# A change to a kernel

A Trainium2 kernel in Tile for eight cores. Each change is traced through the code before it is run; then its result is given, and at the end why.

## The inputs

From the reference program:

~~~python
kernel_name = 'mk_rec_standalone_d1_rec_r8_42b6b2'
_drawn_inputs = setup_float32
def setup_float32(seed: int=0):
    np.random.seed(seed)
    _w = jnp.asarray
    def _rec_inputs():
        import jax
        import jax.numpy as jnp
        _rk = jax.random.key(0)
        r_x = -0.000520686 + 1.00062 * jax.random.normal(jax.random.fold_in(_rk, 1), (2048, 32, 32), jnp.float32)
        return r_x
    r_x = _rec_inputs()
    def _L0_rec_setup():
        import jax, jax.numpy as jnp
        import numpy as np
        def _cin(x, Ws, bs):
            B, F, D = x.shape
            h = x
            directs = []
            n_layers = len(Ws)
            for i, (W, b) in enumerate(zip(Ws, bs)):
                O = W.shape[0]
                H = h.shape[1]
                z = jnp.einsum('bhd,bmd,ohm->bod', h, x, W.reshape(O, H, F))
                z = jax.nn.relu(z + b[None, :, None])
                if i < n_layers - 1:
                    half = O // 2
                    h, direct = (z[:, :half, :], z[:, half:, :])
                else:
                    direct = z
                directs.append(direct)
            out = jnp.concatenate(directs, axis=1)
            return jnp.sum(out, axis=-1)
        key = jax.random.key(0)
        ks = jax.random.split(key, 4)
        B, F, D = (256, 32, 32)
        x = jax.random.normal(ks[0], (B, F, D), dtype=jnp.float32)
        W0 = jax.random.normal(ks[1], (128, 32 * F), dtype=jnp.float32) * 0.05
        W1 = jax.random.normal(ks[2], (128, 64 * F), dtype=jnp.float32) * 0.05
        W2 = jax.random.normal(ks[3], (1, 64 * F), dtype=jnp.float32) * 0.05
        return {'x': x, 'W0': W0, 'b0': jnp.zeros((128,), jnp.float32), 'W1': W1, 'b1': jnp.zeros((128,), jnp.float32), 'W2': W2, 'b2': jnp.zeros((1,), jnp.float32)}
    _L0_rec_all = _L0_rec_setup()
    _L0_rec_in = {k: v for k, v in _L0_rec_all.items() if k in ('W0', 'b0', 'W1', 'b1', 'W2', 'b2')}
    del _L0_rec_all
    return {'r_x': r_x, 'L0_rec_W0': _L0_rec_in['W0'], 'L0_rec_b0': _L0_rec_in['b0'], 'L0_rec_W1': _L0_rec_in['W1'], 'L0_rec_b1': _L0_rec_in['b1'], 'L0_rec_W2': _L0_rec_in['W2'], 'L0_rec_b2': _L0_rec_in['b2']}
def setup_float32(seed=0):
    import zlib
    import numpy as np
    out = dict(_drawn_inputs(seed))
    spreads = {'L0_rec_b0': (0.0, 0.1), 'L0_rec_b1': (0.0, 0.1)}
    factors = {}
    for name, (base, spread) in spreads.items():
        noise = np.random.default_rng([zlib.crc32(name.encode()), seed]).standard_normal(out[name].shape)
        drawn = base * np.exp(spread * noise) if base else spread * noise
        out[name] = jnp.asarray(drawn.astype(out[name].dtype))
    for name, factor in factors.items():
        out[name] = (out[name] * factor).astype(out[name].dtype)
    return out
def setup_inputs():
    return {k: jnp.asarray(v).astype(jnp.bfloat16) for k, v in setup_float32(0).items()}
~~~

## The kernel

This version passes the check below.

~~~python
from contextlib import ExitStack
from concourse import bass, mybir
BF = mybir.dt.bfloat16
F32 = mybir.dt.float32
AF = mybir.ActivationFunctionType
OP = mybir.AluOpType
AX = mybir.AxisListType
def input_shard_spec():
    return {"r_x": (("core_a", "core_b", "hbm"), None, None)}
def view(ap, dims, offset=0):
    return bass.AP(ap.tensor, ap.offset + offset, dims)
def fview(ap, dims, offset=0):
    return bass.AP(ap.tensor, ap.offset + offset, [list(ap.ap[0])] + dims)
def kernel(tc, ins, outs):
    nc = tc.nc
    x, W0, b0, W1, b1, W2, b2 = (
        ins[k] for k in ("r_x", "L0_rec_W0", "L0_rec_b0", "L0_rec_W1", "L0_rec_b1", "L0_rec_W2", "L0_rec_b2")
    )
    out = outs[0]
    G, C, NS, S = 4, 4, 512, 16
    HV = [(0, 256), (256, 512)]
    NPA = 3
    NP3 = 12
    NQV = 4
    PARTS = [(0, 256), (256, 448), (448, 512)]
    with ExitStack() as es:
        cpool = es.enter_context(tc.tile_pool(name="const", bufs=1))
        dpool = es.enter_context(tc.tile_pool(name="dram", bufs=1, space=bass.MemoryType.DRAM))
        xpool = es.enter_context(tc.tile_pool(name="xt", bufs=8))
        apool = es.enter_context(tc.tile_pool(name="a", bufs=4))
        qpool = es.enter_context(tc.tile_pool(name="q", bufs=3))
        ppool = es.enter_context(tc.tile_pool(name="p", bufs=2))
        ppool3 = es.enter_context(tc.tile_pool(name="p3", bufs=2))
        hpool = es.enter_context(tc.tile_pool(name="h", bufs=2))
        psz = es.enter_context(tc.tile_pool(name="psz", bufs=2, space=bass.MemoryType.PSUM))
        psm = es.enter_context(tc.tile_pool(name="psm", bufs=4, space=bass.MemoryType.PSUM))
        es.enter_context(tc.manual_schedule())
        xst = cpool.tile([128, G, NS], BF, name="xst")
        w0n = cpool.tile([128, 32, 32], BF, name="w0n")
        w1n = cpool.tile([128, 64, 32], BF, name="w1n")
        w2p = cpool.tile([128, 128], BF, name="w2p")
        H1P = cpool.tile([128, C, NS], BF, name="h1p")
        bn = cpool.tile([128, 3], BF, name="bn")
        ident = cpool.tile([128, 128], BF, name="ident")
        i4 = cpool.tile([128, 32], BF, name="i4")
        selx = cpool.tile([128, 6, 128], BF, name="selx")
        sela = cpool.tile([128, 4, 128], BF, name="sela")
        selh = cpool.tile([128, 2, 128], BF, name="selh")
        bones = cpool.tile([128, 4], BF, name="bones")
        ones = cpool.tile([128, 128], BF, name="ones")
        bias = cpool.tile([128, 3], F32, name="bias")
        wx = cpool.tile([128, 5, 16, 8], BF, name="wx")
        w0T = cpool.tile([128, 5, 128], BF, name="w0T")
        w1T = cpool.tile([128, 4, 4, 128], BF, name="w1T")
        D = cpool.tile([128, S, NS], BF, name="D")
        ds = cpool.tile([128, G, 128], BF, name="ds")
        osb = cpool.tile([64, G - 1, 129], BF, name="osb")
        osb3 = cpool.tile([48, 129], BF, name="osb3")
        osb4 = cpool.tile([16, 129], BF, name="osb4")
        rmt = cpool.tile([128, G + 1, 128], BF, name="rmt")
        w2y = cpool.tile([128, 128], BF, name="w2y")
        bpad = cpool.tile([128, 129], BF, name="bpad")
        ysb = cpool.tile([64, NS], BF, name="ysb")
        u15 = cpool.tile([128, NS], BF, name="u15")
        xc0 = cpool.tile([128, NS], BF, name="xc0")
        warm = cpool.tile([128, 128], BF, name="warm")
        wa = cpool.tile([128, 2], BF, name="wa")
        nc.vector.memset(warm[:], 0.0)
        nc.vector.memset(wa[:, 0:1], 0.0)
        nc.vector.memset(xc0[32:64, :], 0.0)
        nc.vector.memset(xc0[64:128, :], 0.0)
        xg = x[0:192].rearrange("(b c) f d -> (c f) b d", c=C)
        w1r = W1[:, :].rearrange("o (h m) -> o h m", m=32)
        XS = [dpool.tile([128, NS], BF, name=f"xs{g}") for g in range(G)]
        XS01 = dpool.tile([32, NS], BF, name="xs01")
        def xscratch(g):
            nc.sync.dma_start(out=XS[g][:].rearrange("p (i d) -> p i d", d=32), in_=xg[:, 16 * g:16 * g + 16, :])
        def xscratch3(c):
            nc.sync.dma_start(out=XS[3][32 * c:32 * c + 32, :].rearrange("p (i d) -> p i d", d=32),
                              in_=x[192 + 16 * c:208 + 16 * c].rearrange("i f d -> f i d"))
        def xin(g):
            if g == 0:
                nc.sync.dma_start(out=xst[32:64, 0, :], in_=XS01[:])
                nc.sync.dma_start(out=xst[64:128, 0, :], in_=XS[0][64:128, :])
            else:
                nc.sync.dma_start(out=xst[:, g, :], in_=XS[g][:])
        nc.sync.dma_start(out=xc0[0:32, :].rearrange("p (i d) -> p i d", d=32), in_=xg[0:32, 0:16, :])
        nc.scalar.dma_start(out=w0n[:], in_=W0[:, :].rearrange("o (h m) -> o h m", m=32))
        nc.scalar.activation(wa[:, 1:2], wa[:, 0:1], AF.Relu)
        nc.scalar.dma_start(out=w1n[:, 0:32], in_=w1r[:, 0:32])
        nc.sync.dma_start(out=XS01[:].rearrange("p (i d) -> p i d", d=32), in_=xg[32:64, 0:16, :])
        nc.sync.dma_start(out=XS[0][64:128, :].rearrange("p (i d) -> p i d", d=32), in_=xg[64:128, 0:16, :])
        nc.sync.dma_start(out=w1n[:, 32:64], in_=w1r[:, 32:64])
        nc.gpsimd.memset(ident[:], 0.0)
        nc.gpsimd.affine_select(
            out=ident[:], in_=ident[:], pattern=[[-1, 128]], compare_op=OP.not_equal,
            fill=1.0, base=0, channel_multiplier=1,
        )
        with nc.allow_non_contiguous_dma(reason="bias columns"):
            nc.gpsimd.dma_start(out=bn[:, 0:1], in_=b0[:].rearrange("(o u) -> o u", u=1))
            nc.gpsimd.dma_start(out=bn[:, 1:2], in_=b1[:].rearrange("(o u) -> o u", u=1))
        nc.gpsimd.memset(w2p[:], 0.0)
        w2r = W2[:, :].rearrange("u (h m) -> (u h) m", m=32)
        nc.gpsimd.dma_start(out=w2p[0:64, 96:128], in_=w2r)
        wm = psz.tile([128, NS], F32, name="z0")
        for i in range(16):
            nc.tensor.matmul(wm[:, 0:128], lhsT=warm[:], rhs=warm[:], start=True, stop=True)
        with nc.allow_low_precision(reason="sums of one 1 and zeros"):
            nc.vector.tensor_reduce(out=i4[:], in_=ident[:].rearrange("p (c f) -> p f c", c=4), axis=AX.X, op=OP.add)
        for e in range(2):
            nc.vector.tensor_copy(selx[:, 4 + e, :].rearrange("p (a q j) -> p a q j", a=2, j=8),
                                  fview(i4[:], [[2, 2], [4, 8], [0, 8]], e))
        nc.vector.tensor_copy(selx[:, 0:4, :].rearrange("p k (r j) -> p k r j", j=8), fview(i4[:], [[1, 4], [0, 16], [4, 8]]))
        nc.vector.tensor_copy(sela[0:64].rearrange("p a (r j) -> p a r j", j=8),
                              fview(ident[0:64, :], [[16, 4], [1, 16], [0, 8]]))
        nc.vector.memset(sela[64:128], 0.0)
        nc.gpsimd.tensor_copy(selh[64:128].rearrange("p a (r j) -> p a r j", j=8),
                              fview(ident[64:128, :], [[32, 2], [1, 16], [0, 8]], 80))
        nc.vector.memset(ones[:], 1.0)
        XT, AT, Q, P, H, H1 = {}, {}, {}, {}, {}, {}
        def xload(s):
            g, c = divmod(s, C)
            src, off = (XS01[:], 0) if s == 1 else (XS[g][:], 32 * c * NS)
            XT[s] = xt = xpool.tile([128, 6, NS], BF, name="xt")
            nc.sync.dma_start(out=xt[:, 0:4, :].rearrange("p k n -> p (k n)"),
                              in_=view(src, [[0, 16], [4 * NS, 8], [1, 4 * NS]], off))
            for par in range(2):
                nc.sync.dma_start(out=xt[64 * par:64 * par + 64, 4:6, :].rearrange("p k n -> p (k n)"),
                                  in_=view(src, [[4 * NS, 8], [0, 8], [1, 2 * NS]], off + 2 * par * NS))
        nsel = []
        def xsel(n0, n1, plan):
            if 0 not in XT:
                XT[0] = xpool.tile([128, 6, NS], BF, name="xt")
            for t, e in plan:
                m = psz.tile([128, NS], F32, name="z1") if len(nsel) % 6 >= 4 else psm.tile([128, NS], F32, name="m")
                nsel.append(t)
                nc.tensor.matmul(m[:, 0:n1 - n0], lhsT=selx[:, t, :], rhs=xc0[:, n0:n1], start=True, stop=True)
                dst = XT[0][:, t, n0:n1]
                (nc.scalar.copy if e == "a" else nc.vector.tensor_copy)(dst, m[:, 0:n1 - n0])
        def q01(s, n0=0, n1=NS):
            xt, n = XT[s], n1 - n0
            if s not in Q:
                Q[s] = qpool.tile([128, 5, NS], BF, name="q")
            nc.vector.tensor_tensor(out=Q[s][:, 0:2, n0:n1], in0=fview(xt[:, 0, :], [[0, 2], [1, n]], n0),
                                    in1=xt[:, 4:6, n0:n1], op=OP.mult)
        def q23(s, e, n0=0, n1=NS):
            xt, q, n = XT[s], Q[s], n1 - n0
            e.tensor_tensor(out=q[:, 2:4, n0:n1], in0=xt[:, 1:3, n0:n1], in1=fview(xt[:, 5, :], [[0, 2], [1, n]], n0), op=OP.mult)
        def q4(s, e0, e1, n0=0, n1=NS):
            xt, q, cs = XT[s], Q[s], slice(n0, n1)
            e0.tensor_tensor(out=q[0:64, 4, cs], in0=xt[64:128, 2, cs], in1=xt[64:128, 4, cs], op=OP.mult)
            e1.tensor_tensor(out=q[64:128, 4, cs], in0=xt[64:128, 3, cs], in1=xt[64:128, 5, cs], op=OP.mult)
        def qpoolside(s):
            if s >= NQV:
                q23(s, nc.vector if s in (6, 10) else nc.gpsimd)
            q4(s, nc.gpsimd, nc.gpsimd)
        Z0 = {}
        def l0(s, n0=0, n1=NS):
            q = Q[s]
            Z0[s, n0] = z = psz.tile([128, NS], F32, name="z0")
            for t in range(5):
                nc.tensor.matmul(z[:, n0:n1], lhsT=w0T[:, t, :], rhs=q[:, t, n0:n1], start=(t == 0), stop=(t == 4))
        def l0h(s, n0=0, n1=NS):
            if s not in H:
                H[s] = hpool.tile([128, NS], BF, name="h")
            p = 128 if s == 0 else 64
            nc.scalar.activation(H[s][0:p, n0:n1], Z0[s, n0][0:p, n0:n1], AF.Relu, bias=bias[0:p, 0:1])
            if 0 < s < NPA:
                nc.scalar.activation(H[s][64:128, n0:n1], Z0[s, n0][0:64, n0:n1], AF.Relu, bias=bias[0:64, 0:1])
            if s >= NPA:
                hwrite(s)
                if s == 3:
                    xscratch(2)
                    aread(s)
                    xload(7)
                    return
                if s != 7 and s + (4 if s < 7 else 3) < S:
                    xload(s + (4 if s < 7 else 3))
                aread(s)
                if s > 3:
                    l0evac(s)
        def l0evac(s, n0=0, n1=NS):
            nc.scalar.activation(D[0:64, s, n0:n1], Z0[s, n0][64:128, n0:n1], AF.Relu, bias=bias[64:128, 0:1])
        def asel(s, n0=0, n1=NS, a0=0, a1=4, pool=None):
            if s not in AT:
                AT[s] = apool.tile([128, 4, NS], BF, name="at")
            for a in range(a0, a1):
                m = pool.tile([128, NS], F32, name="z1") if pool else psm.tile([128, NS], F32, name="m")
                nc.tensor.matmul(m[:, 0:n1 - n0], lhsT=sela[:, a, :], rhs=H[s][:, n0:n1], start=True, stop=True)
                nc.scalar.copy(AT[s][:, a, n0:n1], m[:, 0:n1 - n0])
        def asel2(s):
            AT[s] = apool.tile([128, 4, NS], BF, name="at")
            ms = [psm.tile([128, NS], F32, name="m") for a in range(4)]
            for a in range(4):
                w, h = (selh[64:128, a // 2], H[s][64:128]) if a % 2 else (sela[0:64, a], H[s][0:64])
                nc.tensor.matmul(ms[a][:], lhsT=w, rhs=h, start=True, stop=True)
                nc.scalar.copy(AT[s][:, a, :], ms[a][:])
        HS = {}
        def hwrite(s):
            HS[s] = hs = dpool.tile([16, 4, NS], BF, name=f"hs{s}")
            nc.sync.dma_start(out=hs[:].rearrange("h a n -> a h n"), in_=H[s][0:64, :])
        def aread(s):
            AT[s] = at = apool.tile([128, 4, NS], BF, name="at")
            nc.sync.dma_start(out=at[:].rearrange("p a n -> p (a n)"),
                              in_=view(HS[s][:], [[4 * NS, 16], [0, 8], [1, 4 * NS]]))
        def pprod(s, a, w, n0=0, n1=NS):
            xt, at = XT[s], AT[s]
            if s not in P:
                P[s] = ppool.tile([128, 4, 4, NS], BF, name="p")
            nc.vector.tensor_tensor(
                out=P[s][:, a:a + w, :, n0:n1], in0=fview(at[:, a, :], [[NS, w], [0, 4], [1, n1 - n0]], n0),
                in1=fview(xt[:, 0, :], [[0, w], [NS, 4], [1, n1 - n0]], n0), op=OP.mult)
        P3 = {}
        def pprod3(s):
            P3[s] = ppool3.tile([128, 4, NS], BF, name="p3")
            nc.gpsimd.tensor_tensor(out=P3[s][:], in0=fview(AT[s][:, 3, :], [[0, 4], [1, NS]]), in1=XT[s][:, 0:4, :], op=OP.mult)
        Z1, biased = {}, set()
        def l1bias(s, n0, n1, tag):
            biased.add((s, n0))
            Z1[s, n0] = psz.tile([128, NS], F32, name=tag)
            nc.tensor.matmul(Z1[s, n0][:, n0:n1], lhsT=bpad[:, 0:128], rhs=fview(ones[:], [[0, n1 - n0]]), start=True, stop=False)
        def l1(s, a0, a1, n0=0, n1=NS, tag="z1"):
            if (s, n0) not in Z1:
                Z1[s, n0] = psz.tile([128, NS], F32, name=tag)
            for a in range(a0, a1):
                for k in range(4):
                    nc.tensor.matmul(Z1[s, n0][:, n0:n1], lhsT=w1T[:, a, k, :], rhs=(P3[s][:, k, n0:n1] if a == 3 and s in P3 else P[s][:, a, k, n0:n1]),
                                     start=(a + k == 0 and (s, n0) not in biased), stop=(a + k == 6))
        def l1evac(s, n0=0, n1=NS):
            g, c = divmod(s, C)
            if g not in H1:
                H1[g] = H1P[64 * g:64 * g + 64] if g < 2 else hpool.tile([64, C, NS], BF, name="h1")[:]
            nc.scalar.activation(H1[g][:, c, n0:n1], Z1[s, n0][0:64, n0:n1], AF.Relu, bias=bias[0:64, 1:2])
            nc.scalar.activation(D[64:128, s, n0:n1], Z1[s, n0][64:128, n0:n1], AF.Relu, bias=bias[64:128, 1:2])
        T, U, ZT, R = {}, {}, {}, {}
        def tmm(gs, c1):
            for g in gs:
                T[g, c1] = psm.tile([128, NS], F32, name="m")
            for c in range(c1):
                for g in gs:
                    w = w2p[64:128, 0:32] if g == 1 else w2p[0:64, 96:128]
                    nc.tensor.matmul(T[g, c1][32 * c:32 * c + 32, :], lhsT=w, rhs=H1[g][:, c, :], start=True, stop=True)
        def umul(g, c0, c1, n0=0, n1=NS):
            if g not in U:
                U[g] = hpool.tile([128, NS], BF, name="u")
            p = slice(32 * c0, 32 * c1)
            nc.vector.tensor_tensor(out=U[g][p, n0:n1], in0=T[g, c1][p, n0:n1], in1=xst[p, g, n0:n1], op=OP.mult)
        def z2mm(g, c0, c1, k0=0, k1=4):
            nc_ = c1 - c0
            if (g, c0) not in ZT:
                ZT[g, c0] = psm.tile([128, NS], F32, name="m")
            p = slice(32 * c0, 32 * c1)
            for k in range(k0, k1):
                nc.tensor.matmul(ZT[g, c0][:, nc_ * k:nc_ * k + nc_], lhsT=U[g][p, 128 * k:128 * k + 128],
                                 rhs=bones[p, c0:c1], start=True, stop=True)
        def z2relu(g, c0, c1, k0=0, k1=4, eng="a"):
            nc_ = c1 - c0
            if (g, c0) not in R:
                R[g, c0] = hpool.tile([128, 16], F32, name="r")
            cs = slice(nc_ * k0, nc_ * k1)
            if eng == "a":
                nc.scalar.activation(R[g, c0][:, cs], ZT[g, c0][:, cs], AF.Relu, bias=bias[:, 2:3])
            else:
                nc.vector.tensor_scalar(out=R[g, c0][:, cs], in0=ZT[g, c0][:, cs], scalar1=bias[:, 2:3], scalar2=0.0,
                                        op0=OP.add, op1=OP.max)
        def z2mask(g, c0, c1):
            n = c1 - c0
            if g < 3:
                o = rmt[:, g, 0:64].rearrange("p (k b c) -> p k b c", b=4, c=4)
                i0 = fview(R[g, c0][:], [[4, 4], [0, 4], [1, 4]])
                i1 = fview(bones[:], [[0, 4], [1, 4], [0, 4]])
            else:
                o = rmt[:, g, 0:16 * n].rearrange("p (c k b) -> p c k b", c=n, b=4)
                i0 = fview(R[g, c0][:], [[1, n], [n, 4], [0, 4]])
                i1 = fview(bones[:], [[0, n], [0, 4], [1, 4]])
            nc.vector.tensor_tensor(out=o, in0=i0, in1=i1, op=OP.mult)
        E2 = {}
        def dredp(g, nch):
            d = D[:, g * C:g * C + nch, :].rearrange("p c (i d) -> p (c i) d", d=32)
            n = 16 * nch
            e1 = hpool.tile([128, 64, 16], F32, name="e1")
            nc.gpsimd.tensor_tensor(out=e1[:, 0:n], in0=d[:, :, 0:16], in1=d[:, :, 16:32], op=OP.add)
            E2[g] = e2 = hpool.tile([128, 64, 8], F32, name="e2")
            nc.gpsimd.tensor_tensor(out=e2[:, 0:n], in0=e1[:, 0:n, 0:8], in1=e1[:, 0:n, 8:16], op=OP.add)
        def dredv(g, nch):
            o = ds[:, g, 0:64].rearrange("p (i c) -> p c i", c=C) if g < 3 else ds[:, g, 0:64].rearrange("p (c i) -> p c i", c=C)
            with nc.allow_low_precision(reason="sums are rounded to the output dtype"):
                nc.vector.tensor_reduce(out=o[:, 0:nch, :], in_=E2[g][:, 0:16 * nch].rearrange("p (c i) d -> p c i d", c=nch),
                                        axis=AX.X, op=OP.add)
        ds15 = cpool.tile([128, 16], BF, name="ds15")
        def dlast(s, n0, n1, p=128):
            dst = ds[:, 3, 16 * s - 192:16 * s - 176] if s < 15 else ds15[0:p, n0 // 32:n1 // 32]
            with nc.allow_low_precision(reason="sums are rounded to the output dtype"):
                nc.vector.tensor_reduce(out=dst, in_=D[0:p, s, n0:n1].rearrange("p (i d) -> p i d", d=32), axis=AX.X, op=OP.add)
        def assemble(g, n, dst):
            po = psm.tile([128, NS], F32, name="m")
            nc.tensor.matmul(po[:, 128:129], lhsT=rmt[:, g, :], rhs=ones[:, 0:1], start=True, stop=True)
            nc.tensor.matmul(po[:, 0:128], lhsT=ds[:, g, :], rhs=ident[:], start=True, stop=True)
            nc.scalar.copy(dst, po[0:n, 0:129])
        def exchange(src, rows, n):
            every = cpool.tile([rows, 8, n], BF, name=f"every{rows}")
            with tc.collective(replica_groups=[list(range(8))], shared_outs=[every[:]], sems=1) as cc:
                (recv,) = cc.sems
                inc = cc.remote_dma_broadcast_einops(every[:], src, remote_sem=recv, repeat="R p f -> S p R f")
                cc.wait_inc(recv, inc, acquire=[every[:]])
            return every
        ov = out[:, :].rearrange("(r b) f -> b r f", r=8)
        wv = wx[:].rearrange("o t (a q) j -> o t a q j", a=2)
        def wcopy(e, dst, off):
            e.tensor_copy(dst, fview(w0n[:], [[33, 2], [128, 8], [4, 8]], off))
        def wsum(e, dst, e0, npar, b):
            e.tensor_tensor(
                out=dst, in0=fview(w0n[:], [[64, npar], [128, 8], [4, 8]], 32 * e0 + b),
                in1=fview(w0n[:], [[2, npar], [4, 8], [128, 8]], 32 * b + e0), op=OP.add)
        w1f = w1n[:].rearrange("o h m -> o (h m)")
        def w1trans(a0, a1):
            pw = psm.tile([128, 8, 128], BF, name="m")
            for i in range(4 * (a1 - a0)):
                a, k = a0 + i // 4, i % 4
                nc.tensor.transpose(pw[:, i, :], w1f[:, 512 * a + k:512 * a + 512:4], ident[:])
            return pw
        def w1copy(a, pw, i=0):
            nc.scalar.copy(w1T[:, a], pw[:, 4 * i:4 * i + 4, :])
        wsum(nc.gpsimd, wv[:, 3], 1, 2, 2)
        wcopy(nc.gpsimd, wv[:, 4], 66)
        nc.gpsimd.tensor_copy(bias[:, 0:2], bn[:, 0:2])
        nc.gpsimd.memset(bones[:], 0.0)
        for c in range(C):
            nc.gpsimd.memset(bones[32 * c:32 * c + 32, c:c + 1], 1.0)
        nc.gpsimd.memset(ds[:], 0.0)
        nc.gpsimd.memset(rmt[:], 0.0)
        xload(1)
        xload(2)
        xscratch(1)
        xload(3)
        for s in range(4, 7):
            xload(s)
        def w0trans():
            for t0, t1 in ((0, 3), (3, 5)):
                pw = psm.tile([128, 8, 128], BF, name="m")
                for t in range(t0, t1):
                    nc.tensor.transpose(pw[:, t, :], wx[:, t].rearrange("o r j -> o (r j)"), ident[:])
                nc.scalar.copy(w0T[:, t0:t1], pw[:, t0:t1, :])
        xsel(*HV[0], [(0, "v"), (4, "a"), (5, "a"), (1, "a")])
        wcopy(nc.vector, fview(wx[:], [[256, 2], [8, 8], [1, 8]]), 0)
        wsum(nc.vector, wv[:, 0, 1:2], 2, 1, 0)
        wsum(nc.vector, wv[:, 1], 1, 2, 0)
        wsum(nc.vector, wv[:, 2, 1:2], 3, 1, 1)
        xsel(*HV[0], [(2, "v"), (3, "a")])
        q01(0, *HV[0])
        q23(0, nc.vector, *HV[0])
        q4(0, nc.vector, nc.vector, *HV[0])
        xsel(*HV[1], [(4, "a")])
        w0trans()
        xsel(*HV[1], [(0, "v"), (5, "a"), (1, "a")])
        l0(0, *HV[0])
        l0h(0, *HV[0])
        q01(0, *HV[1])
        xsel(*HV[1], [(2, "v"), (3, "v")])
        pw1 = w1trans(0, 1)
        w1copy(0, pw1)
        q23(0, nc.vector, *HV[1])
        q4(0, nc.gpsimd, nc.gpsimd, *HV[1])
        pw1 = w1trans(1, 2)
        asel(0, *HV[0], 0, 2)
        asel(0, *HV[0], 2, 4, psz)
        w1copy(1, pw1)
        pw1 = w1trans(2, 4)
        w1copy(2, pw1)
        l0(0, *HV[1])
        l0h(0, *HV[1])
        w1copy(3, pw1, 1)
        for a in range(4):
            pprod(0, a, 1, *HV[0])
        l1(0, 0, 3, *HV[0])
        l0evac(0, *HV[0])
        asel(0, *HV[1], 0, 2)
        l1(0, 3, 4, *HV[0])
        asel(0, *HV[1], 2, 4)
        l0evac(0, *HV[1])
        nc.gpsimd.tensor_copy(xst[0:32, 0, :], xc0[0:32, :])
        q01(1)
        q23(1, nc.gpsimd)
        q4(1, nc.vector, nc.gpsimd)
        for a in range(4):
            pprod(0, a, 1, *HV[1])
        pw2 = psm.tile([128, NS], F32, name="m")
        nc.tensor.matmul(pw2[:, 0:128], lhsT=w2p[:], rhs=ident[:], start=True, stop=True)
        l0(1)
        nc.scalar.copy(w2y[:], pw2[:, 0:128])
        l0h(1)
        l1evac(0, *HV[0])
        l1(0, 0, 4, *HV[1])
        l0evac(1)
        asel2(1)
        q01(2)
        q23(2, nc.vector)
        q4(2, nc.gpsimd, nc.gpsimd)
        q01(3)
        q23(3, nc.vector)
        q4(3, nc.gpsimd, nc.gpsimd)
        l0(2)
        l0h(2)
        l0(3)
        l0h(3)
        pprod(1, 0, 1)
        l1(1, 0, 1)
        asel2(2)
        l0evac(2)
        l0evac(3)
        l1evac(0, *HV[1])
        for a in range(1, 4):
            pprod(1, a, 1)
        l1(1, 1, 2)
        q01(4)
        qpoolside(4)
        pprod(2, 0, 1)
        pprod(2, 1, 1)
        l1(1, 2, 4)
        l1evac(1)
        q01(5)
        qpoolside(5)
        l0(4)
        l0h(4)
        xin(0)
        pprod(2, 2, 1)
        pprod(2, 3, 1)
        l1(2, 0, 2)
        l0(5)
        l0h(5)
        l1(2, 2, 4)
        l1evac(2)
        nc.gpsimd.dma_start(out=w2p[64:128, 0:32], in_=w2r)
        nc.gpsimd.memset(bpad[:], 0.0)
        nc.gpsimd.memset(u15[64:128, :], 0.0)
        nc.gpsimd.dma_start(out=bpad[0:1, 0:128], in_=view(b1[:], [[128, 1], [1, 128]]))
        nc.gpsimd.dma_start(out=bpad[0:1, 128:129], in_=view(b2[:], [[1, 1], [1, 1]]))
        with nc.allow_non_contiguous_dma(reason="bias column"):
            nc.gpsimd.dma_start(out=bn[:, 2:3], in_=view(b2[:], [[0, 128], [1, 1]]))
        pprod(3, 0, 2)
        q01(6)
        qpoolside(6)
        pprod(3, 2, 2)
        q01(7)
        qpoolside(7)
        TMM, UMUL, DREDV = {8: [0, 1], 12: [2]}, {8: 0, 9: 1, 12: 2}, {5: 0, 10: 1, 13: 2}
        for s in range(3, S - 1):
            t = s + 1
            if s in (5, 8, 11):
                xin((s - 2) // 3)
            l1(s, 0, 1)
            if s in TMM:
                tmm(TMM[s], 4)
            if s == 11:
                assemble(0, 64, osb[:, 0, :])
                assemble(1, 64, osb[:, 1, :])
            l1(s, 1, 2)
            if s == 3:
                l0(6)
                l0h(6)
                xscratch3(0)
                xscratch3(1)
            elif s + 4 < S:
                l0(s + 4)
                l0h(s + 4)
                if s == 4:
                    xscratch3(2)
                    xscratch3(3)
            if t < S - 1:
                pprod(t, 0, 2)
            else:
                pprod(t, 0, 3, *PARTS[0])
            if s + 5 < S:
                q01(s + 5)
                qpoolside(s + 5)
            if s in UMUL:
                umul(UMUL[s], 0, 4)
            if s == 5:
                nc.vector.tensor_copy(bias[:, 2:3], bn[:, 2:3])
            if s in (4, 8, 12):
                dredp(s // 4 - 1, 4)
            if NP3 - 2 <= s < S - 2:
                pprod3(s + 2)
            if s - 1 in UMUL:
                z2mask(UMUL[s - 1], 0, 4)
            if s in DREDV:
                dredv(DREDV[s], 4)
            if s == S - 2:
                py = psm.tile([128, NS], F32, name="m")
                nc.tensor.matmul(py[:], lhsT=w2y[:], rhs=xst[:, 3, :], start=True, stop=True)
                nc.scalar.copy(ysb[:], py[0:64, :])
            if t < S - 1:
                pprod(t, 2, 2 if t < NP3 else 1)
            else:
                pprod(t, 0, 3, *PARTS[1])
                pprod(t, 0, 3, *PARTS[2])
                dlast(12, 0, NS)
                dlast(13, 0, NS)
            l1(s, 2, 4)
            l1evac(s)
            if s == 3:
                l0(7)
                l0h(7)
            if s in UMUL:
                z2mm(UMUL[s], 0, 4)
                z2relu(UMUL[s], 0, 4)
            if s == 13:
                assemble(2, 64, osb[:, 2, :])
                every = exchange(osb[:].rearrange("p g f -> p (g f)"), 64, 3 * 129)
                for q in range(3):
                    nc.sync.dma_start(out=ov[64 * q:64 * q + 64], in_=every[:, :, q * 129:(q + 1) * 129])
        s = S - 1
        z15 = psm.tile([128, NS], F32, name="m")
        H15 = hpool.tile([64, NS], BF, name="h15")
        def hidden(n0, n1):
            z = Z1[s, n0]
            if (s, n0) in biased:
                nc.vector.scalar_tensor_tensor(u15[0:64, n0:n1], z[0:64, n0:n1], 0.0, ysb[:, n0:n1], OP.max, OP.mult)
                return
            nc.vector.tensor_scalar(out=H15[:, n0:n1], in0=z[0:64, n0:n1], scalar1=bias[0:64, 1:2], scalar2=0.0,
                                    op0=OP.add, op1=OP.max)
            nc.vector.tensor_tensor(out=u15[0:64, n0:n1], in0=H15[:, n0:n1], in1=ysb[:, n0:n1], op=OP.mult)
        def direct(n0, n1):
            b = 0.0 if (s, n0) in biased else bias[64:128, 1:2]
            nc.scalar.activation(D[64:128, s, n0:n1], Z1[s, n0][64:128, n0:n1], AF.Relu, bias=b)
        def z2last(n0, n1):
            for k in range(n0 // 128, n1 // 128):
                nc.tensor.matmul(z15[:, k:k + 1], lhsT=ones[:], rhs=bpad[:, 128:129], start=True, stop=False)
                nc.tensor.matmul(z15[:, k:k + 1], lhsT=u15[:, 128 * k:128 * k + 128], rhs=ones[:, 0:1],
                                 start=False, stop=True)
        l1(s, 0, 2, *PARTS[0])
        tmm([3], 3)
        l1(s, 2, 4, *PARTS[0])
        umul(3, 0, 3)
        z2mm(3, 0, 3)
        z2relu(3, 0, 3)
        dlast(14, 0, NS)
        dlast(s, *PARTS[2], 64)
        z2mask(3, 0, 3)
        hidden(*PARTS[0])
        direct(*PARTS[0])
        l1bias(s, *PARTS[1], tag="z0")
        l1(s, 0, 2, *PARTS[1])
        assemble(3, 48, osb3[:])
        l1(s, 2, 4, *PARTS[1])
        dlast(s, *PARTS[0])
        hidden(*PARTS[1])
        l1bias(s, *PARTS[2], tag="z0")
        l1(s, 0, 4, *PARTS[2])
        direct(*PARTS[1])
        hidden(*PARTS[2])
        dlast(s, *PARTS[1])
        with nc.allow_low_precision(reason="sums are rounded to the output dtype"):
            for n in range(*PARTS[2], 32):
                nc.scalar.activation(D[64:128, s, n:n + 32], Z1[s, PARTS[2][0]][64:128, n:n + 32], AF.Relu,
                                     accum_out=ds15[64:128, n // 32:n // 32 + 1])
        every = exchange(osb3[:], 48, 129)
        nc.sync.dma_start(out=ov[192:240], in_=every[:])
        z2last(0, 512)
        nc.vector.scalar_tensor_tensor(rmt[:, 4, 0:16].rearrange("p (k b) -> p k b", b=4), fview(z15[:], [[1, 4], [0, 4]]),
                                       0.0, fview(bones[:], [[0, 4], [1, 4]]), OP.max, OP.mult)
        po = psm.tile([128, NS], F32, name="m")
        nc.tensor.matmul(po[0:16, 128:129], lhsT=rmt[:, 4, 0:16], rhs=ones[:, 0:1], start=True, stop=True)
        nc.tensor.matmul(po[0:16, 0:128], lhsT=ds15[:], rhs=ident[:], start=True, stop=True)
        nc.scalar.copy(osb4[:], po[0:16, 0:129])
        every = exchange(osb4[:], 16, 129)
        nc.sync.dma_start(out=ov[240:256], in_=every[:])
~~~

## The check

Each version is built for the chip and then run in the instruction-level simulator with its race detector on. The run must end, and the outputs must be finite and agree with the reference within bounds. A version can fail by a data race, a semaphore race, a deadlock, NaN or inf, wrong values, a read of memory that it has not written, or a refusal by the build. The simulator fills memory that was never written with NaN and refuses most reads of bytes that still belong to an earlier tile. Tile gives a tile its slot at its first write; tiles of one tag take their slots in the order in which the code first writes them, while other ready work may be reordered; a deadlock over slots is found when the kernel is built.

## Change 1, to the kernel above

~~~diff
--- before.py
+++ after.py
@@ -60,8 +60,10 @@
         rmt = cpool.tile([128, G + 1, 128], BF, name="rmt")
         w2y = cpool.tile([128, 128], BF, name="w2y")
         bpad = cpool.tile([128, 129], BF, name="bpad")
+        rowsel = cpool.tile([64, 31], BF, name="rowsel")
+        z2s = cpool.tile([16, 32], BF, name="z2s")
         ysb = cpool.tile([64, NS], BF, name="ysb")
-        u15 = cpool.tile([128, NS], BF, name="u15")
+        u15 = cpool.tile([64, NS], BF, name="u15")
         xc0 = cpool.tile([128, NS], BF, name="xc0")
         warm = cpool.tile([128, 128], BF, name="warm")
         wa = cpool.tile([128, 2], BF, name="wa")
@@ -292,11 +294,11 @@
             dst = ds[:, 3, 16 * s - 192:16 * s - 176] if s < 15 else ds15[0:p, n0 // 32:n1 // 32]
             with nc.allow_low_precision(reason="sums are rounded to the output dtype"):
                 nc.vector.tensor_reduce(out=dst, in_=D[0:p, s, n0:n1].rearrange("p (i d) -> p i d", d=32), axis=AX.X, op=OP.add)
-        def assemble(g, n, dst):
+        def assemble(g, n, dst, eng=None):
             po = psm.tile([128, NS], F32, name="m")
             nc.tensor.matmul(po[:, 128:129], lhsT=rmt[:, g, :], rhs=ones[:, 0:1], start=True, stop=True)
             nc.tensor.matmul(po[:, 0:128], lhsT=ds[:, g, :], rhs=ident[:], start=True, stop=True)
-            nc.scalar.copy(dst, po[0:n, 0:129])
+            (eng or nc.scalar.copy)(dst, po[0:n, 0:129])
         def exchange(src, rows, n):
             every = cpool.tile([rows, 8, n], BF, name=f"every{rows}")
             with tc.collective(replica_groups=[list(range(8))], shared_outs=[every[:]], sems=1) as cc:
@@ -432,7 +434,8 @@
         l1evac(2)
         nc.gpsimd.dma_start(out=w2p[64:128, 0:32], in_=w2r)
         nc.gpsimd.memset(bpad[:], 0.0)
-        nc.gpsimd.memset(u15[64:128, :], 0.0)
+        nc.gpsimd.memset(rowsel[:], 0.0)
+        nc.gpsimd.memset(rowsel[:, 15:16], 1.0)
         nc.gpsimd.dma_start(out=bpad[0:1, 0:128], in_=view(b1[:], [[128, 1], [1, 128]]))
         nc.gpsimd.dma_start(out=bpad[0:1, 128:129], in_=view(b2[:], [[1, 1], [1, 1]]))
         with nc.allow_non_contiguous_dma(reason="bias column"):
@@ -512,22 +515,32 @@
         s = S - 1
         z15 = psm.tile([128, NS], F32, name="m")
         H15 = hpool.tile([64, NS], BF, name="h15")
-        def hidden(n0, n1):
+        def hidden(n0, n1, half=None):
             z = Z1[s, n0]
             if (s, n0) in biased:
-                nc.vector.scalar_tensor_tensor(u15[0:64, n0:n1], z[0:64, n0:n1], 0.0, ysb[:, n0:n1], OP.max, OP.mult)
+                nc.vector.scalar_tensor_tensor(u15[:, n0:n1], z[0:64, n0:n1], 0.0, ysb[:, n0:n1], OP.max, OP.mult)
                 return
-            nc.vector.tensor_scalar(out=H15[:, n0:n1], in0=z[0:64, n0:n1], scalar1=bias[0:64, 1:2], scalar2=0.0,
-                                    op0=OP.add, op1=OP.max)
-            nc.vector.tensor_tensor(out=u15[0:64, n0:n1], in0=H15[:, n0:n1], in1=ysb[:, n0:n1], op=OP.mult)
+            if half != 1:
+                nc.vector.tensor_scalar(out=H15[:, n0:n1], in0=z[0:64, n0:n1], scalar1=bias[0:64, 1:2], scalar2=0.0,
+                                        op0=OP.add, op1=OP.max)
+            if half == 0:
+                return
+            nc.vector.tensor_tensor(out=u15[:, n0:n1], in0=H15[:, n0:n1], in1=ysb[:, n0:n1], op=OP.mult)
+        def seg(i):
+            z, n = Z1[s, PARTS[2][0]][64:128, :], 32 * i
+            o, acc = D[64:128, s, n:n + 32], ds15[64:128, i:i + 1]
+            with nc.allow_low_precision(reason="sums are rounded to the output dtype"):
+                if i == 15:
+                    nc.vector.tensor_scalar(out=o, in0=z[:, n:n + 32], scalar1=0.0, scalar2=0.0, op0=OP.max, op1=OP.add, accum_out=acc)
+                else:
+                    nc.scalar.activation(o, z[:, n:n + 32], AF.Relu, accum_out=acc)
         def direct(n0, n1):
             b = 0.0 if (s, n0) in biased else bias[64:128, 1:2]
             nc.scalar.activation(D[64:128, s, n0:n1], Z1[s, n0][64:128, n0:n1], AF.Relu, bias=b)
         def z2last(n0, n1):
-            for k in range(n0 // 128, n1 // 128):
-                nc.tensor.matmul(z15[:, k:k + 1], lhsT=ones[:], rhs=bpad[:, 128:129], start=True, stop=False)
-                nc.tensor.matmul(z15[:, k:k + 1], lhsT=u15[:, 128 * k:128 * k + 128], rhs=ones[:, 0:1],
-                                 start=False, stop=True)
+            for i in range(n0 // 32, n1 // 32):
+                nc.tensor.matmul(z15[0:16, 0:32], lhsT=rowsel[:, 15 - i:31 - i], rhs=u15[:, 32 * i:32 * i + 32],
+                                 start=(i == 0), stop=(i == 15))
         l1(s, 0, 2, *PARTS[0])
         tmm([3], 3)
         l1(s, 2, 4, *PARTS[0])
@@ -537,31 +550,29 @@
         dlast(14, 0, NS)
         dlast(s, *PARTS[2], 64)
         z2mask(3, 0, 3)
-        hidden(*PARTS[0])
+        hidden(*PARTS[0], 0)
         direct(*PARTS[0])
         l1bias(s, *PARTS[1], tag="z0")
         l1(s, 0, 2, *PARTS[1])
-        assemble(3, 48, osb3[:])
+        assemble(3, 48, osb3[:], nc.vector.tensor_copy)
+        hidden(*PARTS[0], 1)
+        dlast(s, *PARTS[0])
         l1(s, 2, 4, *PARTS[1])
-        dlast(s, *PARTS[0])
         hidden(*PARTS[1])
         l1bias(s, *PARTS[2], tag="z0")
         l1(s, 0, 4, *PARTS[2])
         direct(*PARTS[1])
         hidden(*PARTS[2])
+        seg(15)
+        seg(14)
         dlast(s, *PARTS[1])
-        with nc.allow_low_precision(reason="sums are rounded to the output dtype"):
-            for n in range(*PARTS[2], 32):
-                nc.scalar.activation(D[64:128, s, n:n + 32], Z1[s, PARTS[2][0]][64:128, n:n + 32], AF.Relu,
-                                     accum_out=ds15[64:128, n // 32:n // 32 + 1])
         every = exchange(osb3[:], 48, 129)
         nc.sync.dma_start(out=ov[192:240], in_=every[:])
         z2last(0, 512)
-        nc.vector.scalar_tensor_tensor(rmt[:, 4, 0:16].rearrange("p (k b) -> p k b", b=4), fview(z15[:], [[1, 4], [0, 4]]),
-                                       0.0, fview(bones[:], [[0, 4], [1, 4]]), OP.max, OP.mult)
+        with nc.allow_low_precision(reason="sums are rounded to the output dtype"):
+            nc.scalar.activation(z2s[:], z15[0:16, 0:32], AF.Relu, bias=bias[0:16, 2:3], accum_out=osb4[:, 128:129])
         po = psm.tile([128, NS], F32, name="m")
-        nc.tensor.matmul(po[0:16, 128:129], lhsT=rmt[:, 4, 0:16], rhs=ones[:, 0:1], start=True, stop=True)
         nc.tensor.matmul(po[0:16, 0:128], lhsT=ds15[:], rhs=ident[:], start=True, stop=True)
-        nc.scalar.copy(osb4[:], po[0:16, 0:129])
+        nc.scalar.copy(osb4[:, 0:128], po[0:16, 0:128])
         every = exchange(osb4[:], 16, 129)
         nc.sync.dma_start(out=ov[240:256], in_=every[:])
~~~

### Trace

1. The diff, in order.
 - New const tiles: `rowsel` [64,31] BF and `z2s` [16,32] BF. `u15` shrinks from 128 to 64 partitions.
 - `assemble` gains `eng`, which replaces the evacuating copy.
 - The memset of `u15[64:128]` goes; two Pool memsets of `rowsel` come in.
 - `hidden` gains `half`. New `seg(i)` handles columns 32i..32i+32 of the last part, with i=15 on Vector and i=14 on Scalar.
 - `z2last` becomes 16 matmuls into `z15[0:16, 0:32]`.
 - In the tail, `hidden` of PARTS[0] is split, `dlast(s, *PARTS[0])` moves ahead of the second `l1`, and the Scalar loop becomes `seg(15)`, `seg(14)`.
 - The masked `rmt[:, 4]` path goes; an activation with `accum_out=osb4[:, 128:129]` replaces it. `po` column 128 is no longer written.

2. Space. Do the new tiles fit?
 - Constants: 14592 through `h1p`, 24896 through `w1T`, 41280 with `D`, 48716 with the remaining larger single tiles, and 59036 with the three `every` tiles (6192+2064+2064). Small tiles (`bn`, `bones`, `bias`, `wa`, `ds15`) add about 160.
 - Pools: xt 8×6144=49152, a 16384, q 15360, p 32768, p3 8192, h tags 2×13376=26752; together 148608.
 - The sum is near 207800, plus about 128 new bytes, against about 208 KiB. About 5 KB remains, so it fits.

3. `rowsel` indices. `memset(rowsel[:, 15:16], 1.0)` leaves a single one at column 15.
 - i=0 uses `rowsel[:, 15:31]`: the one is at local column 0.
 - i=7 uses 8:24: local column 7.
 - i=15 uses 0:16: local column 15.
 Every slice has 16 columns inside the 31. Output row i is therefore the sum over 64 partitions of `u15[:, 32i:32i+32]`, and every other row receives zeros. Both memsets come long before the read, and Tile tracks their overlap. The operands `rowsel` and `u15` both start at partition 0 with K=64.

4. Accumulation flags. `start=(i == 0), stop=(i == 15)` opens one group in z15's bank. The Trainium skill's PSUM page says a first matmul clears the bits of the bank's quadrant and later ones add where the bit is set. All 16 matmuls write the same 16×32 area, so the first overwrites and the other 15 add. Does another group share that bank? `z15` has a psm slot to itself, and the following `po` is a different live tile. The group is clean.

5. Meaning of the new z2 result. Item i occupies columns 32i..32i+32 of `u15`, one per d. The reference takes relu(z+b) for each item and d, then sums d. The new activation computes `AF.Relu` over `z15[0:16, 0:32]` with `bias[0:16, 2:3]` and accumulates along the free dimension into `osb4[:, 128:129]`. That is the same quantity. `bias[:, 2:3]` is written at s == 5 from `bn[:, 2:3]`, many steps earlier, so dropping `bpad[:, 128:129]` loses no bias. `bpad[:, 0:128]`, still read by `l1bias`, keeps its memset and DMA.

6. Coverage of `osb4`. Column 128 comes from the accumulator; columns 0:128 come from `nc.scalar.copy(osb4[:, 0:128], po[0:16, 0:128])`. `po[0:16, 0:128]` is fully written by the matmul with `ds15`; column 128 of `po` is unwritten and unread. All 129 columns are written before the exchange.

7. Coverage of `ds15` [128,16], with a column per item.
 - `dlast(s, *PARTS[0])`: columns 0:8, all partitions.
 - `dlast(s, *PARTS[1])`: columns 8:14, all partitions.
 - `dlast(s, *PARTS[2], 64)`: columns 14:16, partitions 0:64.
 - `seg(14)`, `seg(15)`: columns 14 and 15, partitions 64:128.
 Nothing is left unwritten.

8. `seg(15)` on Vector: `tensor_scalar(op0=OP.max, op1=OP.add, scalar2=0.0, accum_out=acc)`. It reads one PSUM input, writes bf16 to SBUF, and the low-precision guard surrounds it. Is the accumulator a sum of relu values? If op1 is the folding op, it adds relu values; if op1 is elementwise, adding 0.0 changes nothing. The Trainium skill confirms that `tensor_scalar` can have an accumulator output but does not say which op folds it; the written add with 0.0 suits a sum. This is a residual doubt, not a demonstrated fault.

9. PSUM collision. `hidden(*PARTS[2])` and `seg(15)` on Vector and `seg(14)` on Scalar read the bank of `Z1[15, 448]`. The PSUM page makes two engines on one bank × quadrant an error, even for reads. Tile serializes same-bank access by two engines within a tensor, so `seg(14)` waits for `seg(15)`. No unordered pair remains.

10. Split `hidden`. With half=0 the `tensor_scalar` fills `H15[:, 0:256]` and returns; with half=1 only the product runs. At the second call `biased` holds (15,256), not (15,0), so the branch remains the H15 one. Columns 0:256 of `u15` are written there, 256:448 and 448:512 by the biased form. All 64 partitions × 512 columns precede `z2last`.

11. Deadlock. Vector order is now H15, copy of `po`, product, `dlast` P0, `hidden` P1. The copy waits for PE's `assemble(3)`, which follows `l1(s, 0, 2, *PARTS[1])`; those matmuls need `pprod` outputs issued earlier on Vector. `rmt[:, 3]` and `ds[:, 3]` also come from earlier Vector work. PE's later `l1(s, 2, 4, *PARTS[1])` needs nothing behind the copy. `dlast` P0 needs `direct` P0 on Scalar, which waits on `l1` P0 and on Vector's H15 `tensor_scalar` traced just before it. `seg(14)` on Scalar follows `direct` P1 and waits for Vector's `seg(15)`, which waits on `hidden` P2 and PE only. `dlast` P1 waits on `direct` P1, ahead of `seg(14)`. No cycle. First-write order of psm tiles (T3, ZT3, po, z15, po) is unchanged.

12. `osb3` is now written by `nc.vector.tensor_copy` from `po[0:48, 0:129]`, matching [48,129]; the copy precedes the exchange that reads it, and Tile orders the new producer.

13. Weighing. Shapes, coverage, flags and engine order all close. The riskiest new access is the Vector `tensor_scalar` with `accum_out` beside Scalar's read of the same bank; its order is closed by Tile's bank tracking, and its value by `op0=OP.max, op1=OP.add` with 0.0. The forecast is that the version passes.

Verdict before the run: it passes the check (chance of passing: 87 in 100).

### Result

The version passed the check.

## Why change 1 passed

A near version was refused by the build:

~~~text
ValueError: I-1273 (InstTensorCopy): ins[0], tensor 'm_1270', is in PSUM, which the Pool engine (nc.gpsimd) cannot read or write, and the compiler refuses it. Issue this instruction on nc.vector or nc.scalar, or give it a tensor in SBUF
~~~

From that version to this one (the hunks that bear on the fault; 4 others are left out):

~~~diff
--- before.py
+++ after.py
@@ -538,30 +551,28 @@
         dlast(s, *PARTS[2], 64)
         z2mask(3, 0, 3)
-        hidden(*PARTS[0])
+        hidden(*PARTS[0], 0)
+        direct(*PARTS[0])
         l1bias(s, *PARTS[1], tag="z0")
         l1(s, 0, 2, *PARTS[1])
-        assemble(3, 48, osb3[:])
-        direct(*PARTS[0])
+        assemble(3, 48, osb3[:], nc.vector.tensor_copy)
+        hidden(*PARTS[0], 1)
+        dlast(s, *PARTS[0])
         l1(s, 2, 4, *PARTS[1])
         hidden(*PARTS[1])
-        dlast(s, *PARTS[0])
         l1bias(s, *PARTS[2], tag="z0")
         l1(s, 0, 4, *PARTS[2])
         direct(*PARTS[1])
         hidden(*PARTS[2])
+        seg(15)
+        seg(14)
         dlast(s, *PARTS[1])
-        with nc.allow_low_precision(reason="sums are rounded to the output dtype"):
-            for n in range(*PARTS[2], 32):
-                nc.scalar.activation(D[64:128, s, n:n + 32], Z1[s, PARTS[2][0]][64:128, n:n + 32], AF.Relu,
-                                     accum_out=ds15[64:128, n // 32:n // 32 + 1])
         every = exchange(osb3[:], 48, 129)
         nc.sync.dma_start(out=ov[192:240], in_=every[:])
         z2last(0, 512)
-        nc.vector.scalar_tensor_tensor(rmt[:, 4, 0:16].rearrange("p (k b) -> p k b", b=4), fview(z15[:], [[1, 4], [0, 4]]),
-                                       0.0, fview(bones[:], [[0, 4], [1, 4]]), OP.max, OP.mult)
+        with nc.allow_low_precision(reason="sums are rounded to the output dtype"):
+            nc.scalar.activation(z2s[:], z15[0:16, 0:32], AF.Relu, bias=bias[0:16, 2:3], accum_out=osb4[:, 128:129])
         po = psm.tile([128, NS], F32, name="m")
         nc.tensor.matmul(po[0:16, 0:128], lhsT=ds15[:], rhs=ident[:], start=True, stop=True)
-        nc.tensor.matmul(po[0:16, 128:129], lhsT=rmt[:, 4, 0:16], rhs=ones[:, 0:1], start=True, stop=True)
-        nc.gpsimd.tensor_copy(osb4[:], po[0:16, 0:129])
+        nc.scalar.copy(osb4[:, 0:128], po[0:16, 0:128])
         every = exchange(osb4[:], 16, 129)
         nc.sync.dma_start(out=ov[240:256], in_=every[:])
~~~

The easiest place to break this rewrite is the last evacuation of `po`. That tile is matmul output in PSUM, and its result must reach `osb4` in SBUF before the final exchange.

The near version issued `nc.gpsimd.tensor_copy(osb4[:], po[0:16, 0:129])`. The message names an `InstTensorCopy` whose `ins[0]`, `m_1270`, is in PSUM; that Pool copy reads `po`, a PSUM tile of tag `m`, so it is an instruction of exactly this kind. The rule comes from the message, and the PSUM page says the same: GpSimd cannot touch PSUM.

This version prints `nc.scalar.copy(osb4[:, 0:128], po[0:16, 0:128])`, and ScalarE may read PSUM. The kernel before the change was protected likewise by `nc.scalar.copy(osb4[:], po[0:16, 0:129])`. The other moved PSUM reads are also on permitted engines: `nc.vector.tensor_copy` for `osb3`, Vector for `seg(15)`, Scalar for `seg(14)` and for the `z15` activation.

The narrower copy leaves no hole. Column 128 of `osb4` is the activation's `accum_out=osb4[:, 128:129]`, and the unwritten column 128 of `po` is never read. Values hold because `rowsel[:, 15 - i:31 - i]` puts item i's sums in row i, over one group with `start=(i == 0)`.

The trace in hindsight. The pass was decided by steps 3 to 7: the selector indices, the single accumulation group, the bias and the full coverage of `ds15` and `osb4`. The space figures recount: 59036 and 148608, with about 5 KB left.

Step 6 quoted the decisive `nc.scalar.copy(osb4[:, 0:128], po[0:16, 0:128])` but tested only its columns, never whether its engine may read PSUM. That is the near version's fault. Step 13 ranked the `accum_out` access as riskiest instead.

Step 8 left open which op folds the accumulator; the pass shows that the sum is right in the simulator, not which op folds it. No chip run is shown.

To carry over. When a change rewrites a PSUM evacuation or moves it to another engine, check that the issuing engine may access PSUM, which Pool may not, and that every destination column still has a writer.
